# A change to a kernel

A Trainium2 kernel in raw Bass. Each change is traced through the code before it is run; then its result is given, and at the end why.

## The inputs

From the reference program:

~~~python
kernel_name = 'mk_perceiver_d2_seqx_r8_117eb7'
~~~

The reference program's inputs, by name, type and shape:

~~~text
x: float32 [2, 128, 128]
ctx_1024: float32 [2, 2048, 128]
mask_BxS2_ik0: int32 [2, 2048]
L0_xattn_Wq: float32 [128, 128]
L0_xattn_bq: float32 [128]
L0_xattn_Wk: float32 [128, 128]
L0_xattn_bk: float32 [128]
L0_xattn_Wv: float32 [128, 128]
L0_xattn_bv: float32 [128]
L0_xattn_Wo: float32 [128, 128]
L0_xattn_bo: float32 [128]
L0_attn_Wq: float32 [128, 128]
L0_attn_Wk: float32 [128, 128]
L0_attn_Wv: float32 [128, 128]
L0_attn_Wo: float32 [128, 128]
L0_ffn_Wr: float32 [128, 8]
L0_ffn_br: float32 [8]
L0_ffn_W1: float32 [8, 128, 512]
L0_ffn_b1: float32 [8, 512]
L0_ffn_W2: float32 [8, 512, 128]
L0_ffn_b2: float32 [8, 128]
L1_xattn_Wq: float32 [128, 128]
L1_xattn_Wkv: float32 [128, 256]
L1_xattn_Wproj: float32 [128, 128]
L1_xattn_bproj: float32 [128]
L1_attn_W_in: float32 [128, 512]
L1_attn_b_in: float32 [512]
L1_attn_conv_w: float32 [256, 1, 4]
L1_attn_conv_b: float32 [256]
L1_attn_W_bc: float32 [256, 512]
L1_attn_b_bc: float32 [512]
L1_attn_log_decay: float32 [256]
L1_attn_W_out: float32 [256, 128]
L1_attn_b_out: float32 [128]
L1_ffn_w_gate: float32 [512, 128]
L1_ffn_w_up: float32 [512, 128]
L1_ffn_w_down: float32 [128, 512]
~~~

## The kernel

This version passes the check below. Parts that the changes do not touch are left out, as marked.

~~~python
import concourse.bass as bass
from concourse import mybir
from contextlib import ExitStack
import numpy as np
ALU = mybir.AluOpType
ACT = mybir.ActivationFunctionType
AX = mybir.AxisListType
F32 = mybir.dt.float32
BF16 = mybir.dt.bfloat16
I32 = mybir.dt.int32
U32 = mybir.dt.uint32
P = 128
B = 2
H, DH = 16, 8
G = 4
J = H // G
CTX = 2048
NT = CTX // P
NS = 2
E, SLOTS, CAP = 8, 32, 20
HC = 4
# ... lines 22 to 28 stand in the diff
    at, out = 0, {}
    for name, w in widths.items():
        out[name] = (at, at + w)
        at += w
    return out, at
FIRST, FIRST_W = columns(wq=P, wk=P, wv=P, bq=1, bk=1, ctx=B * P)
# ... lines 35 to 41 stand in the diff
FFN, FFN_W = columns(gate=4 * P, up=4 * P, down=4 * P)
def program(nc, d):
    with ExitStack() as ctx:
        def sb(name, shape, dt=F32):
            return ctx.enter_context(nc.sbuf_tensor(name, shape, dt))
# ... lines 47 to 49 left out
        def sem(name):
            if name not in made:
                made[name] = ctx.enter_context(nc.semaphore(name))
            return made[name]
        X = sb("X", [P, B, P])
        first = sb("first", [P, FIRST_W])
        const = sb("const", [P, CONST_W])
# ... lines 57 to 59 left out
        rows = sb("rows", [1, ROWS_W])
        moe = sb("moe", [P, MOE_W])
# ... lines 62 to 64 left out
        scanw = sb("scanw", [P, SCAN_W])
        ffn = sb("ffn", [P, FFN_W])
        mask = sb("mask", [B * NT, P], I32)
        def part(t, table, name):
            a, b = table[name]
            return t[:, a:b]
        def tile(t, b):
            return t[:, b * P:(b + 1) * P]
        ident = part(const, CONST, "ident")
        identb = part(constb, CONSTB, "ident")
# ... lines 75 to 81 stand in the diff
        mv = sb("mv", [P, B, 2])
        veps = sb("veps", [P, B])
        rstd = sb("rstd", [P, B])
        xn = sb("xn", [P, B, P])
# ... lines 86 to 91 left out
        KB = sb("KB", [P, B, J, P])
# ... lines 93 to 98 left out
        PT = sb("PT", [P, 4, NS * J, P])
# ... lines 100 to 137 left out
        lg = sb("lg", [P, B, E])
        lmax = sb("lmax", [P, B])
        lsum = sb("lsum", [P, B])
        prob = sb("prob", [P, B, E])
        top = sb("top", [P, B, 8])
        topi = sb("topi", [P, B, 8], U32)
        topf = sb("topf", [P, B, 2])
        oh1 = sb("oh1", [P, B, E])
# ... lines 146 to 152 stand in the diff
        buf = sb("buf", [P, E, B, SLOTS])
# ... lines 154 to 168 stand in the diff
        wmean = sb("wmean", [P, 3])
        wscale = sb("wscale", [P, 3])
        wtmp = sb("wtmp", [P, HC * P])
        wq3 = sb("wq3", [P, 3, HC * P], BF16)
        amax = sb("amax", [P, B])
        sx = sb("sx", [P, B])
        fx = sb("fx", [P, B])
        ch = sb("ch", [P, B])
        kk = sb("kk", [P, B])
        kd = sb("kd", [P, B])
        qf = sb("qf", [P, B, P])
        xq = sb("xq", [P, B, P], BF16)
        xqT = sb("xqT", [P, B * P], BF16)
        thf = PT[:, 0, :, :].rearrange("p j k -> p (j k)").rearrange("p (b n) -> p b n", b=B)
        hm = PT[:, 1, :, :].rearrange("p j k -> p (j k)").rearrange("p (b n) -> p b n", b=B)
        hq = sb("hq", [P, B, HC * P], BF16)
        hqT = sb("hqT", [P, B, HC, P], BF16)
        hmax = sb("hmax", [P, B])
        sh = sb("sh", [P, B])
        S = ps("S", [P, 4, 512])
        T = ps("T", [P, 2, 512])
        O = ps("O", [P, 512])
        D = ps("D", [P, 512])
        block = ctx.enter_context(nc.Block())
        @block.sync
        def _(e):
            e.dma_start(X[:, :, :], d["x"].rearrange("b t c -> t b c")).then_inc(sem("x_in"), 16)
            e.dma_start(first[:, :], d["first"]).then_inc(sem("first_in"), 16)
            e.dma_start(mask[:, :], d["mask"].rearrange("b (j k) -> (b j) k", k=P)).then_inc(sem("mask_in"), 16)
            e.dma_start(rows[:, :], d["rows"]).then_inc(sem("rows_in"), 16)
# ... lines 199 to 201 left out
            e.dma_start(moe[:, :], d["moe"]).then_inc(sem("moe_in"), 16)
            for i in range(4):
                e.dma_start(w1[:, 2 * i:2 * i + 2, :], d["w1"][:, 2 * i:2 * i + 2, :]).then_inc(sem(f"w1_in{i}"), 16)
            for i in range(2):
                e.dma_start(w2[:, 16 * i:16 * i + 16, :],
                            d["w2"][:, 16 * i:16 * i + 16, :]).then_inc(sem(f"w2_in{i}"), 16)
            e.dma_start(scanw[:, :], d["scanw"]).then_inc(sem("scan_in"), 16)
# ... lines 209 to 226 left out
            for b in range(B):
                e.wait_ge(sem("x_out"), b + 1)
                e.dma_start(d["out"][b], X[:, b, :]).then_inc(sem("stored"), 16)
            e.wait_ge(sem("stored"), 32)
        @block.gpsimd
# ... lines 232 to 238 stand in the diff
                e.memset(t[tuple([slice(None)] * n)], 0.0).then_inc(sem("pool_zero"), 1)
# ... lines 240 to 245 stand in the diff
                    e.tensor_tensor(rstd[:, b:b + 1], veps[:, b:b + 1], neghalf[:, 0:1], ALU.pow).then_inc(sem("rstd"), 1)
            e.wait_ge(sem("pool_const"), 4)
            power(0)
            power(1)
# ... lines 250 to 255 stand in the diff
                for b in range(B):
                    e.tensor_copy(decay[:, ct, b, 1:P],
                                  avec[:, 2 + ct:3 + ct].to_broadcast([P, P - 1])).then_inc(sem("decay"), 1)
            power(3)
            e.wait_ge(sem("wscale"), 1)
            for m in range(3):
                w = ffn[:, m * HC * P:(m + 1) * HC * P]
                if m:
                    e.wait_ge(sem("w_round"), 3 * m)
                e.tensor_scalar(wtmp[:, :], w, wscale[:, m:m + 1], MAGIC, ALU.mult, ALU.add).then_inc(sem("w_round"), 1)
                e.wait_ge(sem("w_round"), 3 * m + 1)
# ... lines 267 to 274 stand in the diff
            e.wait_ge(sem("const_in"), 16)
            e.activation(constb[:, :], const[:, 0:CONSTB_W], ACT.Copy).then_inc(sem("constb"), 1)
            def queries(p, b, source, bias=None):
                for g in range(G):
                    last = e.activation(QZ[:, b, g, :], source, ACT.Identity, scale=group[:, g:g + 1],
                                        bias=0.0 if bias is None else bias[:, g:g + 1])
                last.then_inc(sem(p + "qt"), 1)
            def softmax(p, ns, between=None):
                def exps(i):
                    e.wait_ge(sem(p + "shifted"), i + 1)
                    t = PR[:, i % 4, 0:ns * J, :]
# ... lines 286 to 301 left out
            def xn_transposed(n, b):
                e.wait_ge(sem("xn_t"), B * n + b + 1)
                e.activation(tile(xnT, b), T[:, b, 0:P], ACT.Copy).then_inc(sem("xnT"), 1)
# ... lines 305 to 329 left out
            e.activation(lg[:, :, :], lg[:, :, :], ACT.Exp).then_inc(sem("C_exp"), 1)
# ... lines 331 to 335 left out
            e.activation(avec[:, 0:2], part(scanw, SCAN, "ld"), ACT.Exp).then_inc(sem("decay_exp"), 1)
# ... lines 337 to 341 left out
            e.activation(combT[:, :, :, :].rearrange("p b h t -> p (b h t)"), D[:, :], ACT.Copy).then_inc(sem("C_cts"), 1)
            e.wait_ge(sem("ffn_in"), 16)
            for m in range(3):
                if m:
                    e.wait_ge(sem("wabs"), m)
                e.activation(wjunk[:, :], ffn[:, m * HC * P:(m + 1) * HC * P], ACT.Abs,
                             accum_out=wabs[:, m:m + 1]).then_inc(sem("wabs"), 1)
            for i in range(4):
                e.wait_ge(sem("C_hb"), i + 1)
                t = hid[:, 2 * i:2 * i + 2, :, :]
                e.activation(t, t, ACT.Relu).then_inc(sem("C_h"), 1)
            for b in range(B):
                xn_transposed(3, b)
            for b in range(B):
                e.wait_ge(sem("D_q"), b + 1)
                queries("D_", b, T[:, b, P:2 * P])
            softmax("D_", NS)
            with e.If(e.value_load(most[0:1, 0:1], min_val=0, max_val=NT) > NS):
                for b in range(B):
                    n = e.value_load(cnti[0:1, b:b + 1], min_val=0, max_val=NT)
                    with e.Fori(0, NT) as i:
                        with e.If(n > i):
                            e.wait_ge(sem(f"g_shift{b}"), i + 1)
                            e.activation(gal[:, :], gal[:, :], ACT.Exp)
                            t = PR[:, 0:2, :, :].rearrange("p a j k -> p (a j k)")
# ... lines 367 to 374 stand in the diff
            for ct in range(2):
# ... lines 376 to 389 stand in the diff
                e.activation(thf[:, b, :], S[:, 2 * b, :], ACT.Tanh, scale=ch[:, b:b + 1]).then_inc(sem("F_th"), 1)
            for b in range(B):
                e.wait_ge(sem("F_hqt"), b + 1)
                e.activation(hqT[:, b, :, :].rearrange("p h t -> p (h t)"),
                             T[:, b, :].bitcast(BF16)[:, 0:HC * P], ACT.Copy).then_inc(sem("F_hqs"), 1)
        @block.vector
        def _(e):
            count = [0]
            def link(ins):
# ... lines 399 to 410 stand in the diff
                e.tensor_scalar(veps[:, b:b + 1], mv[:, b, 1:2], EPS, None, ALU.add).then_inc(sem("veps"), 1)
            def normalise(n, b):
                e.wait_ge(sem("rstd"), B * n + b + 1)
                e.tensor_scalar(xn[:, b, :], X[:, b, :], mv[:, b, 0:1], rstd[:, b:b + 1], ALU.subtract,
                                ALU.mult).then_inc(sem("xn"), 1)
            def softmax(p, ns, scale_by=None, between=(), early=None):
                def shift(i):
                    g = i % G
                    k = g if ns == 1 else 2 * (g % 2)
                    sc = S[:, k:k + ns, :].rearrange("p s (j k) -> p s j k", j=J)
# ... lines 421 to 428 left out
                    e.tensor_tensor(PR[:, i % 4, 0:ns * J, :].rearrange("p (s j) k -> p s j k", s=ns), sc, m,
                                    ALU.subtract).then_inc(sem(p + "shifted"), 1)
# ... lines 431 to 449 left out
                            work()
                divide(0, O, 0, G, G)
                divide(1, D, 0, G - 1, 2 * G - 1)
# ... lines 453 to 464 stand in the diff
                normalise(n, 1)
            e.wait_ge(sem("x_in"), 16)
            e.wait_ge(sem("const_in"), 16)
            e.wait_ge(sem("first_in"), 16)
            e.tensor_scalar(bqs[:, :], group, part(first, FIRST, "bq"), None, ALU.mult).then_inc(sem("bqs"), 1)
            def k_of_A():
                e.wait_ge(sem("const_in"), 16)
                e.wait_ge(sem("A_k"), 1)
                for b in range(B):
                    e.scalar_tensor_tensor(KB[:, b, :, :], O[:, b * P:(b + 1) * P].unsqueeze(1).to_broadcast([P, J, P]),
                                           part(first, FIRST, "bk"), delta.unsqueeze(2).to_broadcast([P, J, P]),
                                           ALU.add, ALU.mult).then_inc(sem("A_kb"), 1)
            def kept_tiles():
# ... lines 478 to 480 left out
                e.tensor_scalar(actv[:, :], part(const, CONST, "tile")[0:B * NT], act32[:, 0:1], None, ALU.mult).then_inc(sem("act"), 1)
                e.tensor_scalar(actb[:, :], part(const, CONST, "batch")[0:B * NT], act32[:, 0:1], None, ALU.mult).then_inc(sem("act"), 1)
# ... lines 483 to 511 left out
            def rotate(b):
                banks = (S[:, 0, :], S[:, 2, :]) if b == 0 else (O, D)
                for k, (bank, name, out) in enumerate(zip(banks, ("B_k", "B_q"), (KT[:, :], QT[:, b, :]))):
# ... lines 515 to 518 left out
                    if k == 0:
                        link(last)
                        e.tensor_tensor(KB[:, b, :, :], KT[:, :].unsqueeze(1).to_broadcast([P, J, P]),
                                        delta.unsqueeze(2).to_broadcast([P, J, P]), ALU.mult).then_inc(sem("B_kb"), 1)
# ... lines 523 to 526 left out
            def decay_vector():
                e.wait_ge(sem("decay_exp"), 1)
                link(e.tensor_scalar(avec[:, 0:2], avec[:, 0:2], 1.0, None, ALU.add))
                e.reciprocal(avec[:, 2:4], avec[:, 0:2]).then_inc(sem("avec"), 1)
            def keys_of_D():
                for b in range(B):
                    for s in range(NS):
# ... lines 534 to 537 left out
                        e.tensor_scalar(biasS[0:1, t, :], keepS[:, t, :], 1.0, -NEG, ALU.subtract, ALU.mult)\
                            .then_inc(sem("D_bias"), 1)
                e.wait_ge(sem("D_k"), 1)
                for t in range(B * NS):
                    e.tensor_tensor(KBx[:, t, :, :], O[:, t * P:(t + 1) * P].unsqueeze(1).to_broadcast([P, J, P]),
                                    delta.unsqueeze(2).to_broadcast([P, J, P]), ALU.mult).then_inc(sem("D_kb"), 1)
            second_batch("B_", 2)
            e.wait_ge(sem("C_logits"), 1)
            L = S[:, 2, 0:B * E].rearrange("p (b e) -> p b e", b=B)
            link(e.tensor_reduce(lmax[:, :], L, AX.X, ALU.max))
# ... lines 548 to 579 stand in the diff
            for i in range(4):
                e.wait_ge(sem("C_hp"), i + 1)
                e.tensor_tensor(hid[:, 2 * i:2 * i + 2, :, :].rearrange("p e h s -> p (e h) s"),
# ... lines 583 to 595 stand in the diff
                n = e.value_load(cnti[0:1, b:b + 1], min_val=0, max_val=NT)
                e.memset(gm[:, :], NEG).then_inc(sem(f"g_kvs{b}"), 1)
                e.memset(gV[:, :, DH:DH + 1], 1.0)
                e.memset(gacc[:, :, :], 0.0).then_inc(sem(f"g_acc{b}"), 1)
                e.drain()
                with e.Fori(0, NT) as i:
                    with e.If(n > i):
# ... lines 603 to 605 left out
                        e.tensor_scalar(gbias[0:1, :], gkeep[:, :], 1.0, -NEG, ALU.subtract, ALU.mult)
# ... lines 607 to 623 left out
                        for half in range(2):
                            e.wait_ge(sem(f"g_t{b}"), 2 * i + (half + 1))
                            e.tensor_copy(PT[:, half, :, :].rearrange("p j k -> p (j k)"),
                                          T[:, :, :].rearrange("p a n -> p (a n)")).then_inc(sem(f"g_ts{b}"), 1)
# ... lines 628 to 631 left out
                        e.tensor_tensor(gacc[:, :, :], gsc[:, :, :],
                                        S[:, 0, 0:H * (DH + 1)].rearrange("p (h d) -> p h d", h=H), ALU.add)\
                            .then_inc(sem(f"g_acc{b}"), 1)
                        e.drain()
                e.reciprocal(grd[:, :], gacc[:, :, DH])
                e.drain()
                e.scalar_tensor_tensor(gpad[:, :, 0:DH], gacc[:, :, 0:DH], nanf[:, b:b + 1],
                                       grd[:, :].unsqueeze(2).to_broadcast([P, H, DH]), ALU.mult, ALU.mult)\
                    .then_inc(sem(f"g_pad{b}"), 1)
                e.wait_ge(sem(f"g_back{b}"), 1)
                e.tensor_copy(ON[:, b, :, :].rearrange("p g q -> p (g q)"), O[:, :]).then_inc(sem(f"g_on{b}"), 1)
            softmax("D_", NS, nanf)
# ... lines 644 to 713 stand in the diff
                e.scalar_tensor_tensor(X[:, b, :], (O, D)[b][:, 0:P], kd[:, b:b + 1], X[:, b, :], ALU.mult, ALU.add)\
                    .then_inc(sem("x_out"), 1)
        @block.tensor
        def _(e):
            def mm(out, lhsT, rhs, start=True, stop=True):
                return e.matmul(out, lhsT, rhs, start=start, stop=stop, skip_group_check=True)
            def norm_t(n, b):
                e.wait_ge(sem("xn"), B * n + b + 1)
                e.transpose(T[:, b, 0:P], xn[:, b, :], ident).then_inc(sem("xn_t"), 1)
            def softmax(p, ns, kb, v, bias, early=None):
# ... lines 724 to 752 left out
                def pv(i):
                    b, g = divmod(i, G)
                    e.wait_ge(sem(p + "pt"), (i + 1) * ns)
                    bank, c = (O, g) if b == 0 else (D, g)
# ... lines 757 to 759 left out
                    if i == B * G - 1:
                        e.wait_ge(sem(p + "on"), 1)
                        bank, c = O, 0
# ... lines 763 to 780 left out
            def project(p, b, wo, brow):
                if brow is not None:
                    mm(S[:, b, 0:P], ones[0:1, :], brow, stop=False)
                for g in range(G):
                    e.wait_ge(sem(p + "on"), b + 1 if g < G - 1 or b == 0 else 3)
                    last = mm(S[:, b, 0:P], ON[:, b, g, :], wo[:, g * P:(g + 1) * P],
                              start=(g == 0 and brow is None), stop=(g == G - 1))
                last.then_inc(sem(p + "out"), 1)
            def causal(out, t):
                mm(out, identb, part(constb, CONSTB, "causal").unsqueeze(1).to_broadcast([P, J, P]), stop=False)
            def kept(out, t):
                mm(out, onesb[:, :], biasS[:, t, :].unsqueeze(1).to_broadcast([P, J, P]), stop=False)
            def keep_warm(n):
                for _ in range(n):
                    mm(S[:, 3, :].rearrange("p (j k) -> p j k", j=J), onesb[:, :],
                       onesb[:, :].unsqueeze(1).to_broadcast([P, J, P]))
            e.wait_ge(sem("pool_const"), 4)
            keep_warm(WARM[0])
            e.wait_ge(sem("first_in"), 16)
            fctx = part(first, FIRST, "ctx")
            mm(O[:, 0:B * P], part(first, FIRST, "wk"), fctx).then_inc(sem("A_k"), 1)
            e.wait_ge(sem("rows_in"), 16)
            for b in range(B):
                mm(S[:, 1, b * P:(b + 1) * P], tile(fctx, b), part(first, FIRST, "wv"), stop=False)
                mm(S[:, 1, b * P:(b + 1) * P], ones[0:1, :], part(rows, ROWS, "bv"), start=False).then_inc(sem("A_v"), 1)
# ... lines 806 to 808 left out
            for b in range(B):
                e.wait_ge(sem("xnT"), b + 1)
                mm(T[:, b, P:2 * P], part(first, FIRST, "wq"), tile(xnT, b)).then_inc(sem("A_q"), 1)
            e.wait_ge(sem("constb"), 1)
            e.wait_ge(sem("act"), 2)
            mm(D[0:1, 0:B * NT], actv[:, :], ident[0:B * NT, 0:B * NT])
            mm(D[:, B * NT:B * NT + B], ones[0:B * NT, :], actb[:, :]).then_inc(sem("act_t"), 1)
            def project_A(b):
# ... lines 817 to 822 stand in the diff
            e.wait_ge(sem("self_in"), 16)
            for b in range(B):
                norm_t(1, b)
                e.wait_ge(sem("xnT"), B + b + 1)
                banks = (S[:, 0, :], S[:, 2, :]) if b == 0 else (O, D)
                for bank, names, done in zip(banks, (("wk", "wks"), ("wq", "wqs")), ("B_k", "B_q")):
                    for k, w in enumerate(names):
                        last = mm(bank[:, k * P:(k + 1) * P], part(selfw, SELF, w), tile(xnT, b))
                    last.then_inc(sem(done), 1)
# ... lines 832 to 837 stand in the diff
            e.wait_ge(sem("moe_in"), 16)
            for b in range(B):
                norm_t(2, b)
                e.wait_ge(sem("xnT"), 2 * B + b + 1)
                mm(S[:, 2, b * E:(b + 1) * E], tile(xnT, b), part(moe, MOE, "wr"), stop=False)
                last = mm(S[:, 2, b * E:(b + 1) * E], ones[0:1, :], part(rows, ROWS, "br"), start=False)
            last.then_inc(sem("C_logits"), 1)
            e.wait_ge(sem("cross_in"), 16)
            e.wait_ge(sem("ctxS_in"), 16 * B * NS)
            mm(O[:, :], part(cross, CROSS, "wk"), ctxS[:, :, :].rearrange("p s k -> p (s k)")).then_inc(sem("D_k"), 1)
# ... lines 848 to 861 stand in the diff
                    q = 2 * b + h
                    last = e.transpose(D[:, q * P:(q + 1) * P],
                                       comb[:, b * E + 4 * h:b * E + 4 * h + 4, :].rearrange("p e s -> p (e s)"), ident)
            last.then_inc(sem("C_ct"), 1)
            e.wait_ge(sem("C_bufs"), 2)
            for i in range(4):
                e.wait_ge(sem(f"w1_in{i}"), 16)
                for k in range(2 * HC):
                    ex, hc = 2 * i + k // HC, k % HC
                    last = mm(S[:, i, k * B * SLOTS:(k + 1) * B * SLOTS], w1[:, ex, hc * P:(hc + 1) * P],
# ... lines 872 to 895 stand in the diff
            keep_warm(WARM[3])
            for b in range(B):
                norm_t(3, b)
            for b in range(B):
                e.wait_ge(sem("xnT"), 3 * B + b + 1)
                mm(T[:, b, P:2 * P], part(cross, CROSS, "wq"), tile(xnT, b)).then_inc(sem("D_q"), 1)
            e.wait_ge(sem("D_bias"), B * NS)
            def general(b):
                n = e.value_load(cnti[0:1, b:b + 1], min_val=0, max_val=NT)
                with e.Fori(0, NT) as i:
                    with e.If(n > i):
# ... lines 907 to 909 left out
                        mm(T[:, 0, P:2 * P], gctx[:, :], part(cross, CROSS, "wv")).then_inc(sem(f"g_kv{b}"), 1)
# ... lines 911 to 934 left out
            softmax("D_", NS, KBx, VX, kept)
# ... lines 936 to 939 left out
            for b in range(B):
                project("D_", b, part(cross, CROSS, "wo"), part(rows, ROWS, "bproj"))
            keep_warm(WARM[4])
            for b in range(B):
# ... lines 944 to 951 stand in the diff
                for kt in range(2):
                    last = mm(T[:, ct, 0:B * P], wbc[:, kt * 512 + ct * P:kt * 512 + (ct + 1) * P], su[:, kt, :],
                              start=(kt == 0), stop=(kt == 1))
                last.then_inc(sem("E_b"), 1)
            for ct in range(2):
                for kt in range(2):
# ... lines 958 to 971 stand in the diff
            e.wait_ge(sem("w_round"), 9)
            for b in range(B):
                mm(S[:, 2 * b, :], tile(xqT, b), wq3[:, 0, :]).then_inc(sem("F_gate"), 1)
                mm(S[:, 2 * b + 1, :], tile(xqT, b), wq3[:, 1, :]).then_inc(sem("F_gate"), 1)
            for b in range(B):
                e.wait_ge(sem("F_hq"), b + 1)
                for hc in range(HC):
                    last = e.transpose(T[:, b, :].bitcast(BF16)[:, hc * P:(hc + 1) * P], hq[:, b, hc * P:(hc + 1) * P], identb)
# ... lines 980 to 1004 left out
def layout(i):
# ... lines 1006 to 1025 left out
    a["first"] = pack(FIRST, FIRST_W, dict(
        wq=i["L0_xattn_Wq"].T, wk=i["L0_xattn_Wk"].T, wv=i["L0_xattn_Wv"].T, bq=i["L0_xattn_bq"][:, None],
        bk=i["L0_xattn_bk"][:, None], ctx=ctxT[:, :, 0:P].reshape(P, B * P)))
    a["const"] = constants()
    a["woA"] = heads(i["L0_xattn_Wo"].T).reshape(P, G, P)
    wqT, wkT = i["L0_attn_Wq"].T, i["L0_attn_Wk"].T
# ... lines 1032 to 1038 stand in the diff
    a["w1"] = i["L0_ffn_W1"].transpose(1, 0, 2)
    a["w2"] = i["L0_ffn_W2"].reshape(E * HC, P, P).transpose(1, 0, 2)
    a["cross"] = pack(CROSS, CROSS_W, dict(wq=i["L1_xattn_Wq"], wk=i["L1_xattn_Wkv"][:, 0:P],
                                           wv=i["L1_xattn_Wkv"][:, P:2 * P], wo=heads(i["L1_xattn_Wproj"])))
    a["scanw"] = pack(SCAN, SCAN_W, dict(
        win=i["L1_attn_W_in"], bin=cols(i["L1_attn_b_in"], 4), cw=tiles(i["L1_attn_conv_w"][:, 0, :], 2),
        cb=cols(i["L1_attn_conv_b"], 2), bbc=cols(i["L1_attn_b_bc"], 4), ld=cols(i["L1_attn_log_decay"], 2),
        wout=tiles(i["L1_attn_W_out"], 2), wbc=tiles(i["L1_attn_W_bc"], 2)))
    a["ffn"] = pack(FFN, FFN_W, dict(gate=i["L1_ffn_w_gate"].T, up=i["L1_ffn_w_up"].T,
                                     down=tiles(np.ascontiguousarray(i["L1_ffn_w_down"].T), 4)))
# ... lines 1049 to 1060 left out
~~~

## The check

Each version is built for the chip and then run in the instruction-level simulator with its race detector on. The run must end, and the outputs must be finite and agree with the reference within bounds. A version can fail by a data race, a semaphore race, a deadlock, NaN or inf, wrong values, a read of memory that it has not written, or a refusal by the build. The simulator fills memory that was never written with NaN and refuses most reads of bytes that still belong to an earlier tile.

## Change 1, to the kernel above

~~~diff
--- before.py
+++ after.py
@@ -22,7 +22,7 @@
 EPS = 1e-5
 SCALE = DH ** -0.5
 NEG = -1e30
-WARM = (9, 8, 8, 8, 8)
+WARM = (9, 8, 8, 8, 8, 0, 0, 4, 4, 6)
 ZEROED = 13
 MAGIC = 1.5 * 2 ** 23
 def columns(**widths):
@@ -35,7 +35,7 @@
 CONST, CONST_W = columns(ident=P, causal=P, before=P, cos=P, sin=P, delta=J, slot=SLOTS, tile=1, batch=B, expert=E, group=G)
 CONSTB, CONSTB_W = columns(ident=P, causal=P, before=P)
 SELF, SELF_W = columns(wq=P, wqs=P, wk=P, wks=P, wv=P, wo=G * P)
-ROWS, ROWS_W = columns(bv=P, bo=P, br=E, bproj=P, bout=P)
+ROWS, ROWS_W = columns(bv=P, bo=P, br=E, bproj=P, bout=P, cb=P)
 MOE, MOE_W = columns(wr=E, b1=E * HC, b2=2 * P)
 CROSS, CROSS_W = columns(wq=P, wk=P, wv=P, wo=G * P)
 SCAN, SCAN_W = columns(win=4 * P, bin=4, cw=8, cb=2, bbc=4, ld=2, wout=2 * P, wbc=8 * P)
@@ -75,7 +75,7 @@
         delta = part(const, CONST, "delta")
         group = part(const, CONST, "group")
         ones = sb("ones", [P, P])
-        twos = sb("twos", [1, P])
+        fours = sb("fours", [1, P])
         onesb = sb("onesb", [P, P], BF16)
         neghalf = sb("neghalf", [P, B])
         stats = sb("stats", [P, B, 6])
@@ -146,7 +146,8 @@
         oh = sb("oh", [P, B, E])
         ohb = sb("ohb", [P, B, E], BF16)
         gates = sb("gates", [P, B, E])
-        eq = sb("eq", [P, B * E, SLOTS])
+        far = sb("far", [P, B, E])
+        place = sb("place", [P, B, E])
         disp = sb("disp", [P, B * E, SLOTS])
         comb = sb("comb", [P, B * E, SLOTS])
         combT = sb("combT", [P, B, 2, P])
@@ -154,15 +155,16 @@
         hid = PR[:, 0:2, :, :].rearrange("p a j k -> p (a j k)").rearrange("p (e h s) -> p e h s", e=E, h=HC)
         ysb = sb("ysb", [P, B, 2, P])
         upad = sb("upad", [P, 2, B, P + 3])
-        conv = sb("conv", [P, 2, B, P])
+        conv = sb("conv", [P, B, P])
         th = sb("th", [P, 2, B * P])
         su = sb("su", [P, 2, B * P])
         thg = sb("thg", [P, 2, B * P])
         bT = sb("bT", [P, 2, B * P])
-        cT = sb("cT", [P, 2, B * P])
         st = sb("st", [P, 2, B * P])
         decay = sb("decay", [P, 2, B, P])
         avec = sb("avec", [P, 4])
+        taps = sb("taps", [P, 4, P])
+        bbc2 = sb("bbc2", [P, 2])
         bgh = sb("bgh", [P, 2])
         wabs = sb("wabs", [P, 3])
         wjunk = sb("wjunk", [P, HC * P])
@@ -232,7 +234,7 @@
         def _(e):
             e.memset(neghalf[:, :], -0.5).then_inc(sem("pool_const"), 1)
             e.memset(ones[:, :], 1.0).then_inc(sem("pool_const"), 1)
-            e.memset(twos[:, :], 2.0).then_inc(sem("pool_const"), 1)
+            e.memset(fours[:, :], 4.0).then_inc(sem("pool_const"), 1)
             e.memset(onesb[:, :], 1.0).then_inc(sem("pool_const"), 1)
             for t in (VA, VB, VX, upad, decay, gpad, OD, gV, biasS, gbias):
                 n = len(t.shape)
@@ -240,6 +242,9 @@
             e.wait_ge(sem("pool_zero"), 3)
             for t in (VA, VB, VX):
                 e.memset(t[:, :, :, DH:DH + 1], 1.0).then_inc(sem("pool_zero"), 1)
+            def power_both(n):
+                e.wait_ge(sem("veps"), B * (n + 1))
+                e.tensor_tensor(rstd[:, :], veps[:, :], neghalf[:, :], ALU.pow).then_inc(sem("rstd"), B)
             def power(n):
                 for b in range(B):
                     e.wait_ge(sem("veps"), B * n + b + 1)
@@ -250,6 +255,10 @@
             power(2)
             e.wait_ge(sem("scan_in"), 16)
             e.tensor_scalar(bgh[:, :], part(scanw, SCAN, "bin")[:, 2:4], 0.5, None, ALU.mult).then_inc(sem("bgh"), 1)
+            e.tensor_scalar(bbc2[:, :], part(scanw, SCAN, "bbc")[:, 2:4], 2.0, None, ALU.mult).then_inc(sem("bgh"), 1)
+            for k in range(4):
+                e.tensor_scalar(taps[:, k, :], ident, part(scanw, SCAN, "cw")[:, 4 + k:5 + k], None, ALU.mult)\
+                    .then_inc(sem("taps"), 1)
             e.wait_ge(sem("avec"), 1)
             e.wait_ge(sem("pool_zero"), 5)
             for ct in range(2):
@@ -267,8 +276,8 @@
                 e.tensor_scalar(wtmp[:, :], wtmp[:, :], MAGIC, 1.0, ALU.subtract, ALU.min).then_inc(sem("w_round"), 1)
                 e.wait_ge(sem("w_round"), 3 * m + 2)
                 e.tensor_scalar(wq3[:, m, :], wtmp[:, :], -1.0, None, ALU.max).then_inc(sem("w_round"), 1)
-            power(4)
-            power(5)
+            power_both(4)
+            power_both(5)
         @block.scalar
         def _(e):
             e.dma_start(const[:, :], d["const"]).then_inc(sem("const_in"), 16)
@@ -367,8 +376,8 @@
                             e.activation(t, t, ACT.Exp).then_inc(sem(f"g_exp{b}"), 1)
             for b in range(B):
                 xn_transposed(4, b)
-            for ct in range(2):
-                e.wait_ge(sem("E_u"), ct + 1)
+            for k, ct in enumerate((1, 0)):
+                e.wait_ge(sem("E_u"), k + 1)
                 e.activation(upad[:, ct, :, 3:P + 3], S[:, ct, 0:B * P].rearrange("p (b t) -> p b t", b=B),
                              ACT.Identity, bias=part(scanw, SCAN, "bin")[:, ct:ct + 1]).then_inc(sem("E_up"), 1)
             e.wait_ge(sem("bgh"), 1)
@@ -376,14 +385,11 @@
                 e.wait_ge(sem("E_g"), ct + 1)
                 e.activation(thg[:, ct, :], S[:, 2 + ct, 0:B * P], ACT.Tanh, scale=0.5,
                              bias=bgh[:, ct:ct + 1]).then_inc(sem("E_thg"), 1)
-            for ct in range(2):
-                e.wait_ge(sem("E_conv"), ct + 1)
-                e.activation(th[:, ct, :], conv[:, ct, :, :].rearrange("p b t -> p (b t)"), ACT.Tanh,
-                             scale=0.5).then_inc(sem("E_th"), 1)
-            for ct in range(2):
-                e.wait_ge(sem("E_c"), ct + 1)
-                e.activation(cT[:, ct, :], (O, D)[ct][:, 0:B * P], ACT.Identity, scale=0.5,
-                             bias=part(scanw, SCAN, "bbc")[:, 2 + ct:3 + ct]).then_inc(sem("E_cs"), 1)
+            e.wait_ge(sem("E_convp"), 1)
+            e.activation(th[:, 1, :], T[:, 0, 0:B * P], ACT.Tanh, scale=0.5).then_inc(sem("E_th"), 1)
+            e.wait_ge(sem("E_conv"), 1)
+            e.activation(th[:, 0, :], conv[:, :, :].rearrange("p b t -> p (b t)"), ACT.Tanh,
+                         scale=0.5).then_inc(sem("E_th"), 1)
             for b in range(B):
                 e.wait_ge(sem("F_gate"), 2 * b + 1)
                 e.wait_ge(sem("F_ch"), 1)
@@ -399,12 +405,13 @@
                 count[0] += 1
                 ins.then_inc(sem("dve_step"), 1)
                 e.wait_ge(sem("dve_step"), count[0])
-            def residual(p, b, half=False):
+            def step(ins):
+                count[0] += 1
+                ins.then_inc(sem("dve_step"), 1)
+                return count[0]
+            def residual(p, b):
                 e.wait_ge(sem(p + "out"), b + 1)
-                if half:
-                    link(e.scalar_tensor_tensor(X[:, b, :], S[:, b, 0:P], 0.5, X[:, b, :], ALU.mult, ALU.add))
-                else:
-                    link(e.tensor_tensor(X[:, b, :], X[:, b, :], S[:, b, 0:P], ALU.add))
+                link(e.tensor_tensor(X[:, b, :], X[:, b, :], S[:, b, 0:P], ALU.add))
             def moments(b):
                 link(e.bn_stats(stats[:, b, :], X[:, b, :]))
                 link(e.bn_aggr(mv[:, b, :], stats[:, b, :]))
@@ -453,12 +460,27 @@
                 if early:
                     early()
                 divide(1, O, G - 1, G, 2 * G)
-            def first_batch(p, half=False):
-                residual(p, 0, half)
+            def first_batch(p):
+                residual(p, 0)
                 moments(0)
-            def second_batch(p, n, half=False, meanwhile=None):
+            def both_batches(p, n, factor=None):
+                e.wait_ge(sem(p + "out"), B)
+                if factor is None:
+                    link(e.tensor_tensor(X[:, :, :], X[:, :, :], S[:, 0:B, 0:P], ALU.add))
+                else:
+                    link(e.scalar_tensor_tensor(X[:, :, :], S[:, 0:B, 0:P], factor, X[:, :, :], ALU.mult, ALU.add))
+                for b in range(B):
+                    last = e.bn_stats(stats[:, b, :], X[:, b, :])
+                link(last)
+                for b in range(B):
+                    last = e.bn_aggr(mv[:, b, :], stats[:, b, :])
+                link(last)
+                e.tensor_scalar(veps[:, :], mv[:, :, 1], EPS, None, ALU.add).then_inc(sem("veps"), B)
+                for b in range(B):
+                    normalise(n, b)
+            def second_batch(p, n, meanwhile=None):
                 normalise(n, 0)
-                residual(p, 1, half)
+                residual(p, 1)
                 moments(1)
                 if meanwhile:
                     meanwhile()
@@ -548,32 +570,39 @@
             e.tensor_tensor(lg[:, :, :], L, lmax[:, :].unsqueeze(2).to_broadcast([P, B, E]), ALU.subtract)\
                 .then_inc(sem("C_lg"), 1)
             e.wait_ge(sem("C_exp"), 1)
+            for b in range(B):
+                last = e.max(top[:, b, :], lg[:, b, :])
+            link(last)
+            for b in range(B):
+                last = e.max_index(topi[:, b, :], top[:, b, :], lg[:, b, :])
+            link(last)
+            e.tensor_copy(topf[:, :, :], topi[:, :, 0:2])
             link(e.tensor_reduce(lsum[:, :], lg[:, :, :], AX.X, ALU.add))
+            ex = part(const, CONST, "expert")
+            for b in range(B):
+                e.tensor_scalar(oh1[:, b, :], ex, topf[:, b, 0:1], None, ALU.is_equal)
             link(e.reciprocal(lmax[:, :], lsum[:, :]))
-            link(e.tensor_tensor(prob[:, :, :], lg[:, :, :], lmax[:, :].unsqueeze(2).to_broadcast([P, B, E]), ALU.mult))
-            for b in range(B):
-                last = e.max(top[:, b, :], prob[:, b, :])
-            link(last)
-            for b in range(B):
-                last = e.max_index(topi[:, b, :], top[:, b, :], prob[:, b, :])
-            link(last)
-            link(e.tensor_copy(topf[:, :, :], topi[:, :, 0:2]))
-            ex = part(const, CONST, "expert")
-            for b in range(B):
-                last = e.tensor_scalar(oh1[:, b, :], ex, topf[:, b, 0:1], None, ALU.is_equal)
-            link(last)
+            for b in range(B):
+                e.scalar_tensor_tensor(ohb[:, b, :], ex, topf[:, b, 1:2], oh1[:, b, :], ALU.is_equal, ALU.add)\
+                    .then_inc(sem("C_oh"), 1)
+            e.tensor_tensor(prob[:, :, :], lg[:, :, :], lmax[:, :].unsqueeze(2).to_broadcast([P, B, E]), ALU.mult)
             for b in range(B):
                 last = e.scalar_tensor_tensor(oh[:, b, :], ex, topf[:, b, 1:2], oh1[:, b, :], ALU.is_equal, ALU.add)
             link(last)
-            e.tensor_copy(ohb[:, :, :], oh[:, :, :]).then_inc(sem("C_oh"), 1)
+            e.tensor_scalar(far[:, :, :], oh[:, :, :], 1.0, -2.0 * P, ALU.subtract, ALU.mult)
             link(e.tensor_tensor(gates[:, :, :], oh[:, :, :], prob[:, :, :], ALU.mult))
             e.wait_ge(sem("C_cnt"), 1)
-            link(e.tensor_tensor(eq[:, :, :], S[:, 3, 0:B * E].unsqueeze(2).to_broadcast([P, B * E, SLOTS]),
-                                 part(const, CONST, "slot").unsqueeze(1).to_broadcast([P, B * E, SLOTS]), ALU.is_equal))
-            for t, w, done in ((disp, oh, "C_disp"), (comb, gates, "C_comb")):
-                e.tensor_tensor(t[:, :, :], eq[:, :, :],
-                                w[:, :, :].rearrange("p b e -> p (b e)").unsqueeze(2).to_broadcast([P, B * E, SLOTS]),
-                                ALU.mult).then_inc(sem(done), 1)
+            link(e.tensor_tensor(place[:, :, :], S[:, 3, 0:B * E].rearrange("p (b e) -> p b e", b=B), far[:, :, :], ALU.add))
+            def over_slots(t, b):
+                return t[:, b, :].unsqueeze(2).to_broadcast([P, E, SLOTS])
+            for b in range(B):
+                e.tensor_tensor(disp[:, b * E:(b + 1) * E, :], over_slots(place, b),
+                                part(const, CONST, "slot").unsqueeze(1).to_broadcast([P, E, SLOTS]), ALU.is_equal)\
+                    .then_inc(sem("C_disp"), 1)
+            e.wait_ge(sem("C_disp"), B)
+            for b in range(B):
+                e.tensor_tensor(comb[:, b * E:(b + 1) * E, :], disp[:, b * E:(b + 1) * E, :], over_slots(gates, b), ALU.mult)\
+                    .then_inc(sem("C_comb"), 1)
             keys_of_D()
             decay_vector()
             b1 = part(moe, MOE, "b1")
@@ -583,13 +612,14 @@
                                 S[:, i, :].rearrange("p (q s) -> p q s", q=2 * HC),
                                 b1[:, 2 * HC * i:2 * HC * (i + 1)].unsqueeze(2).to_broadcast([P, 2 * HC, B * SLOTS]),
                                 ALU.add).then_inc(sem("C_hb"), 1)
-            e.wait_ge(sem("C_y"), 1)
-            e.tensor_tensor(ysb[:, :, :, :].rearrange("p b h c -> p b (h c)"), O[:, :].rearrange("p (b n) -> p b n", b=B),
-                            part(moe, MOE, "b2").unsqueeze(1).to_broadcast([P, B, 2 * P]), ALU.add).then_inc(sem("C_ys"), 1)
+            for b in range(B):
+                e.wait_ge(sem("C_y"), b + 1)
+                e.tensor_tensor(ysb[:, b, :, :].rearrange("p h c -> p (h c)"), (O, D)[b][:, 0:2 * P],
+                                part(moe, MOE, "b2"), ALU.add).then_inc(sem("C_ys"), 1)
             first_batch("C_")
             def weight_scales():
                 e.wait_ge(sem("F_wsum"), 1)
-                link(e.tensor_scalar(wmean[:, :], D[:, 0:3], 1.0 / (HC * P * P), EPS, ALU.mult, ALU.max))
+                link(e.tensor_scalar(wmean[:, :], T[:, 0, 0:3], 1.0 / (HC * P * P), EPS, ALU.mult, ALU.max))
                 e.reciprocal(wscale[:, :], wmean[:, :]).then_inc(sem("wscale"), 1)
             second_batch("C_", 3, meanwhile=weight_scales)
             def general(b):
@@ -644,70 +674,69 @@
             with e.If(e.value_load(most[0:1, 0:1], min_val=0, max_val=NT) > NS):
                 for b in range(B):
                     general(b)
-            first_batch("D_")
-            second_batch("D_", 4)
+            both_batches("D_", 4)
             cw, cb = part(scanw, SCAN, "cw"), part(scanw, SCAN, "cb")
-            for ct in range(2):
-                e.wait_ge(sem("E_up"), ct + 1)
-                link(e.tensor_scalar(conv[:, ct, :, :], upad[:, ct, :, 3:P + 3], cw[:, 4 * ct + 3:4 * ct + 4],
-                                     cb[:, ct:ct + 1], ALU.mult, ALU.add))
-                for k in range(3):
-                    ins = e.scalar_tensor_tensor(conv[:, ct, :, :], upad[:, ct, :, k:k + P],
-                                                 cw[:, 4 * ct + k:4 * ct + k + 1], conv[:, ct, :, :], ALU.mult, ALU.add)
-                    if k < 2:
-                        link(ins)
-                    else:
-                        ins.then_inc(sem("E_conv"), 1)
-            for ct in range(2):
-                e.wait_ge(sem("E_th"), ct + 1)
-                e.scalar_tensor_tensor(su[:, ct, :], th[:, ct, :], 1.0, conv[:, ct, :, :].rearrange("p b t -> p (b t)"),
-                                       ALU.add, ALU.mult).then_inc(sem("E_su"), 1)
+            e.wait_ge(sem("E_up"), 2)
+            link(e.tensor_scalar(conv[:, :, :], upad[:, 0, :, 3:P + 3], cw[:, 3:4], cb[:, 0:1], ALU.mult, ALU.add))
+            for k in range(3):
+                ins = e.scalar_tensor_tensor(conv[:, :, :], upad[:, 0, :, k:k + P], cw[:, k:k + 1], conv[:, :, :],
+                                             ALU.mult, ALU.add)
+                if k < 2:
+                    link(ins)
+                else:
+                    ins.then_inc(sem("E_conv"), 1)
+            convs = (T[:, 0, 0:B * P], conv[:, :, :].rearrange("p b t -> p (b t)"))
+            for k, ct in enumerate((1, 0)):
+                e.wait_ge(sem("E_th"), k + 1)
+                e.scalar_tensor_tensor(su[:, ct, :], th[:, ct, :], 1.0, convs[k], ALU.add, ALU.mult).then_inc(sem("E_su"), 1)
             e.wait_ge(sem("decay"), 4)
+            e.wait_ge(sem("E_thg"), 2)
+            e.wait_ge(sem("bgh"), 2)
             for ct in range(2):
                 e.wait_ge(sem("E_b"), ct + 1)
                 link(e.tensor_scalar(bT[:, ct, :], T[:, ct, 0:B * P], 0.5, part(scanw, SCAN, "bbc")[:, ct:ct + 1],
                                      ALU.mult, ALU.add))
                 link(e.tensor_tensor_scan(st[:, ct, :], decay[:, ct, :, :].rearrange("p b t -> p (b t)"), bT[:, ct, :],
                                           0.0, ALU.mult, ALU.add))
-            e.wait_ge(sem("E_thg"), 2)
-            e.wait_ge(sem("E_cs"), 2)
-            link(e.scalar_tensor_tensor(thg[:, :, :], thg[:, :, :], 1.0, cT[:, :, :], ALU.add, ALU.mult))
-            e.tensor_tensor(su[:, :, :], thg[:, :, :], st[:, :, :], ALU.mult).then_inc(sem("E_y"), 1)
-            first_batch("E_", half=True)
-            second_batch("E_", 5, half=True)
+                link(e.scalar_tensor_tensor(thg[:, ct, :], thg[:, ct, :], 1.0, st[:, ct, :], ALU.add, ALU.mult))
+            for ct in range(2):
+                e.wait_ge(sem("E_c"), ct + 1)
+                e.scalar_tensor_tensor(su[:, ct, :], (O, D)[ct][:, 0:B * P], bbc2[:, ct:ct + 1], thg[:, ct, :], ALU.add,
+                                       ALU.mult).then_inc(sem("E_y"), 1)
+            both_batches("E_", 5, 0.25)
             e.wait_ge(sem("xn"), 12)
-            def quantise(ins3, src, peak, scale, factor, tmp, out):
-                link(e.tensor_scalar(peak, peak, EPS, None, ALU.max))
-                link(e.reciprocal(scale, peak))
-                e.tensor_scalar(factor, peak, 1.0 / 127.0, None, ALU.mult)
-                link(e.tensor_scalar(scale, scale, 127.0, None, ALU.mult))
-                for k, (t, s) in enumerate(zip(tmp, src)):
-                    last = e.tensor_scalar(t, s, scale[:, k:k + 1], MAGIC, ALU.mult, ALU.add)
-                link(last)
-                for t in tmp:
-                    last = e.tensor_scalar(t, t, MAGIC - 128.0, MAGIC + 127.0, ALU.max, ALU.min)
-                link(last)
-                for t, o in zip(tmp, out):
-                    last = e.tensor_scalar(o, t, MAGIC, None, ALU.subtract)
-                return last
+            def quantise(src, peak, factor, scale, tmp, out, done):
+                link(e.tensor_scalar(factor, peak, EPS, 1.0 / 127.0, ALU.max, ALU.mult))
+                link(e.reciprocal(scale, factor))
+                rounded = [step(e.tensor_scalar(tmp[:, b, :], src[:, b, :], scale[:, b:b + 1], MAGIC, ALU.mult, ALU.add))
+                           for b in range(B)]
+                for b in range(B):
+                    e.wait_ge(sem("dve_step"), rounded[b])
+                    e.tensor_scalar(out[:, b, :], tmp[:, b, :], MAGIC, 127.0, ALU.subtract, ALU.min).then_inc(sem(done), 1)
             link(e.tensor_reduce(amax[:, :], xn[:, :, :], AX.X, ALU.max, apply_absolute_value=True))
-            quantise(None, [xn[:, b, :] for b in range(B)], amax[:, :], sx[:, :], fx[:, :],
-                     [qf[:, b, :] for b in range(B)], [xq[:, b, :] for b in range(B)]).then_inc(sem("F_xq"), 1)
+            quantise(xn, amax[:, :], fx[:, :], sx[:, :], qf, xq, "F_xq")
             link(e.tensor_scalar(ch[:, :], fx[:, :], wmean[:, 0:1], 0.5, ALU.mult, ALU.mult))
             link(e.tensor_tensor(kk[:, :], ch[:, :], fx[:, :], ALU.mult))
             e.tensor_scalar(kk[:, :], kk[:, :], wmean[:, 1:2], None, ALU.mult).then_inc(sem("F_ch"), 1)
             e.wait_ge(sem("F_xqt"), 1)
             e.tensor_copy(xqT[:, :], T[:, 0, :].bitcast(BF16)[:, 0:B * P]).then_inc(sem("F_xqs"), 1)
+            silu = []
             for b in range(B):
                 e.wait_ge(sem("F_th"), b + 1)
-                e.wait_ge(sem("F_ch"), 1)
+                silu.append(step(e.scalar_tensor_tensor(hm[:, b, :], thf[:, b, :], 1.0, S[:, 2 * b, :], ALU.add,
+                                                        ALU.mult)))
+            e.wait_ge(sem("F_ch"), 1)
+            product = []
+            for b in range(B):
                 e.wait_ge(sem("F_gate"), 2 * b + 2)
-                link(e.scalar_tensor_tensor(hm[:, b, :], thf[:, b, :], 1.0, S[:, 2 * b, :], ALU.add, ALU.mult))
-                link(e.scalar_tensor_tensor(hm[:, b, :], hm[:, b, :], kk[:, b:b + 1], S[:, 2 * b + 1, :], ALU.mult,
-                                            ALU.mult))
-                link(e.tensor_reduce(hmax[:, b:b + 1], hm[:, b, :], AX.X, ALU.max, apply_absolute_value=True))
-                quantise(None, [hm[:, b, :]], hmax[:, b:b + 1], sh[:, b:b + 1], kd[:, b:b + 1], [thf[:, b, :]],
-                         [hq[:, b, :]]).then_inc(sem("F_hq"), 1)
+                e.wait_ge(sem("dve_step"), silu[b])
+                product.append(step(e.scalar_tensor_tensor(hm[:, b, :], hm[:, b, :], kk[:, b:b + 1],
+                                                           S[:, 2 * b + 1, :], ALU.mult, ALU.mult)))
+            for b in range(B):
+                e.wait_ge(sem("dve_step"), product[b])
+                last = e.tensor_reduce(hmax[:, b:b + 1], hm[:, b, :], AX.X, ALU.max, apply_absolute_value=True)
+            link(last)
+            quantise(hm, hmax[:, :], kd[:, :], sh[:, :], thf, hq, "F_hq")
             link(e.tensor_scalar(kd[:, :], kd[:, :], wmean[:, 2:3], None, ALU.mult))
             for b in range(B):
                 e.wait_ge(sem("F_out"), b + 1)
@@ -817,6 +846,7 @@
                 e.wait_ge(sem("woA_in"), 16)
                 project("A_", b, woA[:, :, :].rearrange("p g c -> p (g c)"), part(rows, ROWS, "bo"))
             e.wait_ge(sem("A_va"), B)
+            keep_warm(WARM[5])
             softmax("A_", 1, KB, VA, causal, early=lambda: project_A(0))
             project_A(1)
             keep_warm(WARM[1])
@@ -832,6 +862,7 @@
                 mm(T[:, b, P:2 * P], tile(xnT, b), part(selfw, SELF, "wv")).then_inc(sem("B_v"), 1)
             def project_B(b):
                 project("B_", b, part(selfw, SELF, "wo"), None)
+            keep_warm(WARM[6])
             softmax("B_", 1, KB, VB, causal, early=lambda: project_B(0))
             project_B(1)
             keep_warm(WARM[2])
@@ -848,14 +879,14 @@
             for t in range(B * NS):
                 last = mm(D[:, t * P:(t + 1) * P], ctxS[:, t, :], part(cross, CROSS, "wv"))
             last.then_inc(sem("D_v"), 1)
-            e.wait_ge(sem("C_oh"), 1)
+            e.wait_ge(sem("C_oh"), B)
             mm(S[:, 3, 0:B * E], part(constb, CONSTB, "before"), ohb[:, :, :].rearrange("p b e -> p (b e)"))\
                 .then_inc(sem("C_cnt"), 1)
-            e.wait_ge(sem("C_disp"), 1)
-            for b in range(B):
+            for b in range(B):
+                e.wait_ge(sem("C_disp"), b + 1)
                 mm(T[:, b, 0:E * SLOTS], xn[:, b, :], disp[:, b * E:(b + 1) * E, :].rearrange("p e s -> p (e s)"))\
                     .then_inc(sem("C_buf"), 1)
-            e.wait_ge(sem("C_comb"), 1)
+            e.wait_ge(sem("C_comb"), B)
             e.wait_ge(sem("D_va"), B * NS)
             for b in range(B):
                 for h in range(2):
@@ -872,24 +903,24 @@
                               buf[:, ex, :, :].rearrange("p b s -> p (b s)"))
                 last.then_inc(sem("C_hp"), 1)
             e.wait_ge(sem("D_kb"), B * NS)
-            for h in range(2):
-                e.wait_ge(sem("C_h"), 2 * h + 2)
-                e.wait_ge(sem(f"w2_in{h}"), 16)
-                for b in range(B):
-                    q = 2 * b + h
+            e.wait_ge(sem("wabs"), 3)
+            mm(T[:, 0, 0:3], ones[:, :], wabs[:, :]).then_inc(sem("F_wsum"), 1)
+            e.wait_ge(sem("C_cts"), 1)
+            for b in range(B):
+                for h in range(2):
+                    if b == 0:
+                        e.wait_ge(sem("C_h"), 2 * h + 2)
+                        e.wait_ge(sem(f"w2_in{h}"), 16)
                     for hc in range(HC):
                         for j in range(4):
                             ex = 4 * h + j
-                            last = e.matmul(O[32 * j:32 * j + 32, q * P:(q + 1) * P],
+                            last = e.matmul((O, D)[b][32 * j:32 * j + 32, h * P:(h + 1) * P],
                                             hid[:, ex, hc, b * SLOTS:(b + 1) * SLOTS], w2[:, ex * HC + hc, :],
                                             start=(hc == 0), stop=(hc == HC - 1), tile_position=(0, 32 * j),
                                             skip_group_check=True)
-            last.then_inc(sem("C_y"), 1)
-            e.wait_ge(sem("wabs"), 3)
-            e.wait_ge(sem("C_cts"), 1)
-            mm(D[:, 0:3], ones[:, :], wabs[:, :]).then_inc(sem("F_wsum"), 1)
-            e.wait_ge(sem("C_ys"), 1)
-            for b in range(B):
+                last.then_inc(sem("C_y"), 1)
+            for b in range(B):
+                e.wait_ge(sem("C_ys"), b + 1)
                 for h in range(2):
                     last = mm(S[:, b, 0:P], combT[:, b, h, :], ysb[:, b, h, :], start=(h == 0), stop=(h == 1))
                 last.then_inc(sem("C_out"), 1)
@@ -944,8 +975,17 @@
                 norm_t(4, b)
             e.wait_ge(sem("xnT"), 5 * B)
             win = part(scanw, SCAN, "win")
-            for ct in range(4):
+            for ct in (1, 0, 2, 3):
                 mm(S[:, ct, 0:B * P], tile(win, ct), xnT[:, :]).then_inc(sem("E_u" if ct < 2 else "E_g"), 1)
+            e.wait_ge(sem("taps"), 4)
+            for b in range(B):
+                mm(T[:, 0, b * P:(b + 1) * P], part(rows, ROWS, "cb"), ones[0:1, :], start=(b == 0), stop=False)
+            e.wait_ge(sem("E_up"), 1)
+            for k in range(4):
+                last = mm(T[:, 0, 0:B * P].rearrange("p (b t) -> p b t", b=B), taps[:, k, :], upad[:, 1, :, k:k + P],
+                          start=False, stop=(k == 3))
+            last.then_inc(sem("E_convp"), 1)
+            keep_warm(WARM[7])
             wbc = part(scanw, SCAN, "wbc")
             for ct in range(2):
                 e.wait_ge(sem("E_su"), 2)
@@ -958,14 +998,16 @@
                     last = mm((O, D)[ct][:, 0:B * P], wbc[:, kt * 512 + (2 + ct) * P:kt * 512 + (3 + ct) * P], su[:, kt, :],
                               start=(kt == 0), stop=(kt == 1))
                 last.then_inc(sem("E_c"), 1)
-            e.wait_ge(sem("E_y"), 1)
+            keep_warm(WARM[8])
+            e.wait_ge(sem("E_y"), 2)
             wout = part(scanw, SCAN, "wout")
             for b in range(B):
                 for kt in range(2):
                     mm(S[:, b, 0:P], su[:, kt, b * P:(b + 1) * P], wout[:, kt * P:(kt + 1) * P], start=(kt == 0), stop=False)
-                mm(S[:, b, 0:P], twos[0:1, :], part(rows, ROWS, "bout"), start=False).then_inc(sem("E_out"), 1)
-            e.wait_ge(sem("F_xq"), 1)
-            for b in range(B):
+                mm(S[:, b, 0:P], fours[0:1, :], part(rows, ROWS, "bout"), start=False).then_inc(sem("E_out"), 1)
+            keep_warm(WARM[9])
+            for b in range(B):
+                e.wait_ge(sem("F_xq"), b + 1)
                 last = e.transpose(T[:, 0, :].bitcast(BF16)[:, b * P:(b + 1) * P], xq[:, b, :], identb)
             last.then_inc(sem("F_xqt"), 1)
             e.wait_ge(sem("F_xqs"), 1)
@@ -1032,7 +1074,8 @@
     a["selfw"] = pack(SELF, SELF_W, dict(wq=wqT, wqs=wqT[:, swap], wk=wkT, wks=wkT[:, swap], wv=i["L0_attn_Wv"].T,
                                          wo=heads(i["L0_attn_Wo"].T)))
     a["rows"] = pack(ROWS, ROWS_W, dict(bv=i["L0_xattn_bv"], bo=i["L0_xattn_bo"], br=i["L0_ffn_br"],
-                                        bproj=i["L1_xattn_bproj"], bout=i["L1_attn_b_out"]), 1)
+                                        bproj=i["L1_xattn_bproj"], bout=i["L1_attn_b_out"],
+                                        cb=i["L1_attn_conv_b"][P:2 * P]), 1)
     b1 = i["L0_ffn_b1"].reshape(E, HC, P).transpose(2, 0, 1).reshape(P, E * HC)
     b2 = np.repeat(i["L0_ffn_b2"].reshape(2, 4, P).transpose(1, 0, 2), 32, axis=0).reshape(P, 2 * P)
     a["moe"] = pack(MOE, MOE_W, dict(wr=i["L0_ffn_Wr"], b1=b1, b2=b2))
~~~

### Trace

**Step 1. The hunks in order.**
- Constants: `WARM` grows to ten entries (indices 5 and 6 are 0, 7 and 8 are 4, 9 is 6). `ROWS` gains `cb`.
- Buffers: `twos` becomes `fours`; `eq` and `cT` go; `far`, `place`, `taps` and `bbc2` come; `conv` loses its `ct` dimension.
- Pool: `fours` memset, `power_both` (semaphores `veps`, `rstd`), `bbc2` and four `taps`, then `power_both(4)` and `(5)`.
- Scalar: `E_u` order becomes (1, 0); th 1 reads `T[:, 0, 0:256]`; the `cT` activations go.
- Vector: `step`, `both_batches`, routing rewritten through `place`, `ysb` per batch from `O` and `D`, `weight_scales` reads `T[:, 0, 0:3]`, scan and quantise rewritten.
- Tensor: warm calls 5 to 9, `C_oh`/`C_disp`/`C_comb` counts, `F_wsum` moved to `T` bank 0, `C_y` split over `O` and `D`, a tap convolution into `T[:, 0]`, `E_y` count 2, `F_xq` per batch.
- Layout: `cb` packed in `rows`.

**Step 2. Norm counts.** Does `veps` reach the waits of `power_both`? Norms 0 to 3 give 2 each, so 8. `both_batches("D_", 4)` adds `B` = 2 for 10, and `power_both(4)` waits `B * (n + 1)` = 10. Norm 5 gives 12. `rstd` rises 8 to 10, and `normalise(4, b)` waits 9 and 10. The counts meet. The new `wait_ge(sem("veps"), 10)` has one source, the Vector queue.

**Step 3. Routing.** `max` now runs on `lg` after the exponential, unscaled; dividing by a positive sum keeps the order. `topf` is written, then `link(e.tensor_reduce(lsum...))`, a later instruction on the in-order Vector queue, is waited on before `oh1` reads `topf`. `oh1` is followed by `link(e.reciprocal(...))` before `ohb` reads it. `ohb` raises `C_oh` twice and the Tensor queue waits `B`. `far` is 0 for a chosen expert and 256 otherwise ((0-1) * -256), so `place` misses every slot for an unchosen one. `disp` takes `C_disp` to 1 and 2; Tensor waits `b + 1`, and `comb` waits 2. This part holds.

**Step 4. `F_wsum` in `T` bank 0.** Formerly the sums sat in `D[:, 0:3]`; now:
`mm(T[:, 0, 0:3], ones[:, :], wabs[:, :]).then_inc(sem("F_wsum"), 1)`.
The earlier `T` users, the `C_buf` matmuls, are covered by `e.wait_ge(sem("C_bufs"), 2)`. So is the write safe on its front side? Yes, by that line.

What about the back side: who writes `T[:, 0, 0:128]` next, and does it wait for the Vector read? Tensor order after the sum: the `C_y` groups, `C_out`, `keep_warm(WARM[3])`, then `norm_t(3, 0)`:
`e.wait_ge(sem("xn"), B * n + b + 1)` with n = 3, b = 0 gives 7, then `e.transpose(T[:, b, 0:P], xn[:, b, :], ident)` writes `T[:, 0, 0:128]`.

**Step 5. When `xn` reaches 7.** Vector order: `first_batch("C_")`, then `second_batch("C_", 3, meanwhile=weight_scales)`. Its body is `normalise(n, 0)`, `residual(p, 1)`, `moments(1)`, then `meanwhile()`. `normalise(3, 0)` increments `xn` to 7. Only after the batch 1 add, `bn_stats`, `bn_aggr` and the `veps` step does `weight_scales` issue
`link(e.tensor_scalar(wmean[:, :], T[:, 0, 0:3], ...))`.
Nothing on the Tensor queue waits on `wscale`, `veps` or a later Vector step between `xn` = 7 and the transpose. `keep_warm(WARM[3])` takes time but orders nothing and needs no wait of its own. The transpose therefore overwrites columns 0 to 2 with no edge from the read, and the read has several linked Vector operations ahead of it. The sum would probably be gone already. The same physical bank would also be touched by TensorE write and VectorE read; the Trainium skill's PSUM page says the chip does not arbitrate such a meeting and raises a collision.

In the old code bank `D` was free until `D_` work, so the move is what opens this.

**Step 6. The `C_y` split.** `D` is written for batch 1 after `C_cts`, which follows the Scalar copy of `D` into `combT`. `O` is written after `D_kb` = 4, the last Vector reads of `O`. `ysb` reads follow `C_y` 1 and 2. These orders hold.

**Step 7. `keep_warm(WARM[7])`, four matmuls.** `keep_warm` writes `S[:, 3, :]`, the whole bank. Just before, `for ct in (1, 0, 2, 3)` put `S[:, 3, 0:256]` there, and the Scalar queue reads it by `e.activation(thg[:, ct, :], S[:, 2 + ct, 0:B * P], ...)` at ct = 1, after both `upad` activations. Which Tensor wait covers that read? Before the warm call only `taps` at 4 and `E_up` at 1 are waited on. `E_up` = 1 comes from the first `upad` activation, ahead of the second one and of both `thg` activations. So bank 3 is overwritten with no order against the read: a second race.

**Step 8. The rest of the scan.** The tap group starts with `start=(b == 0)` and then accumulates in bank 0 of `T`: b = 1 overwrites its columns because their bits are clear. The E_b matmuls into `T[:, 0]` wait `E_su` 2, after the last Vector read of the convolution there. With th at 0.5 and `su` doubled, `bbc2` doubled, and `fours` with 0.25, the scale factors agree. `keep_warm(WARM[8])` and `(9)` write bank 3 after `E_su` 2; `su` need not follow the second `thg`, so the first of these adds no cover. Quantise rounding is per batch with `F_xq` 1 and 2, which matches.

**Step 9. Weighing.** No count mismatch or illegal operand shows in the printed lines. The first fault met is the unordered transpose into `T[:, 0, 0:128]` against the read of `T[:, 0, 0:3]`; it would also give wrong `wmean` values, but the missing order is what a race detector reports first. The `S` bank 3 overwrite is a second, independent one. The forecast is a data race.

Verdict before the run: it fails with a data race (chance of passing: 3 in 100).

### Result

The version failed with a data race.

~~~text
PsumBankConflict: PSUM bank conflict (core 0): DVE READ(T) and the earlier PE WRITE(T) both use PSUM bank 4, partitions 0-31, and nothing orders them: the earlier instruction is PE instruction #354 and engine DVE is only synchronized with PE instructions through #345.
Prior Instruction I-1757 :  PE Matmult wait:S[xn]>=7 out=[dt.float32@T_set:[[1024, 128], [1, 128]]] in=[dt.float32@const_set:[[691, 128], [1, 128]], dt.float32@xn_set:[[256, 128], [1, 128]]] start_tensor_calc=True stop_tensor_calc=True is_transpose=True tile_size=(128, 128) tile_position=(0, 0)  update:S[xn_t]++1
Current Instruction I-949 : DVE TensorScalarPtr wait:S[F_wsum]>=1 out=[dt.float32@wmean_set:[[3, 128], [1, 3]]] in=[dt.float32@T_set:[[1024, 128], [1, 3]], 0.0000152587890625, 0.00001] op0=AluOpType.mult reverse0=False op1=AluOpType.max reverse1=False apply_transpose=False is_tensor_scalar_addr=False is_scalar_tensor_tensor=False is_tensor_tensor_scan=False negate_second_output=False  update:S[dve_step]++1
~~~

## Trying a fix

Steps 4 and 5: PE #354 is the `xn>=7` transpose, while DVE's `wmean` read is synchronized only through #345. Bank 1 is rewritten only after `xn` = 8, behind that read. Step 7's overwrite needs `E_thg`; `su[:, 0, :]`, rewritten at `E_c` 1, needs `E_c` 2.

~~~diff
--- before.py
+++ after.py
@@ -620,5 +620,5 @@
             def weight_scales():
                 e.wait_ge(sem("F_wsum"), 1)
-                link(e.tensor_scalar(wmean[:, :], T[:, 0, 0:3], 1.0 / (HC * P * P), EPS, ALU.mult, ALU.max))
+                link(e.tensor_scalar(wmean[:, :], T[:, 1, 0:3], 1.0 / (HC * P * P), EPS, ALU.mult, ALU.max))
                 e.reciprocal(wscale[:, :], wmean[:, :]).then_inc(sem("wscale"), 1)
             second_batch("C_", 3, meanwhile=weight_scales)
@@ -701,5 +701,5 @@
                 link(e.scalar_tensor_tensor(thg[:, ct, :], thg[:, ct, :], 1.0, st[:, ct, :], ALU.add, ALU.mult))
             for ct in range(2):
-                e.wait_ge(sem("E_c"), ct + 1)
+                e.wait_ge(sem("E_c"), 2)
                 e.scalar_tensor_tensor(su[:, ct, :], (O, D)[ct][:, 0:B * P], bbc2[:, ct:ct + 1], thg[:, ct, :], ALU.add,
                                        ALU.mult).then_inc(sem("E_y"), 1)
@@ -905,5 +905,5 @@
             e.wait_ge(sem("D_kb"), B * NS)
             e.wait_ge(sem("wabs"), 3)
-            mm(T[:, 0, 0:3], ones[:, :], wabs[:, :]).then_inc(sem("F_wsum"), 1)
+            mm(T[:, 1, 0:3], ones[:, :], wabs[:, :]).then_inc(sem("F_wsum"), 1)
             e.wait_ge(sem("C_cts"), 1)
             for b in range(B):
@@ -986,4 +986,5 @@
                           start=False, stop=(k == 3))
             last.then_inc(sem("E_convp"), 1)
+            e.wait_ge(sem("E_thg"), 2)
             keep_warm(WARM[7])
             wbc = part(scanw, SCAN, "wbc")
~~~

The batch 1 transpose waits for `xn` at 8, which Vector raises after the linked `wmean` read, so bank 1 needs no new wait. `E_thg` reaches 2 from matmuls already issued, and both `E_c` groups precede the `E_y` wait, so neither added order closes a cycle. `C_bufs` at 2 still frees bank 1 first. Counts and space stay the same. The remaining risk is a further fault hidden in the rewritten scan, quantiser or left-out lines; a pass is more likely. Chance of passing: 82 in 100.

The patched version passed the check.

The run confirms that the patched version passes; it was not run on a chip. Moving the sums to `T[:, 1, 0:3]` cures the reported fault. The added `E_thg` and `E_c` waits close two pairs seen only by reading, and no run tested them alone. Waiting for `E_c` at 2 gives up overlap of the first `su` write with the second group; a separate output buffer would keep it. That `C_bufs` frees bank 1 rests on left-out lines.

## Why change 1 failed

A Tensor wait covers a Vector read only if its count is raised after that read; here that nothing orders the pair comes from the message and the code. Before the change the sums lay in `D`, which `norm_t(3, b)` does not write. A chip would be harmed: the sums can be overwritten, and the Trainium skill's PSUM page calls simultaneous PE write and Vector read of one bank and quadrant an unarbitrated hardware error.

The trace in hindsight. The forecast was right. One clause of step 8 is false: `su` does follow the second `thg`, because `E_su` needs `E_th`, which the Scalar queue raises only after both `thg` activations, so `E_su` at 2 orders `keep_warm(WARM[8])` behind the read of `S[:, 3, 0:256]`. Steps 4 and 5 decided it. Step 4's front side rests partly on left-out lines that raise `C_bufs`. The failing run stopped at this pair, so step 7's `S[:, 3, :]` overwrite was never reported; by the code it stands, and the patched version orders it with the `E_thg` wait. Step 8 missed another unordered pair, also never reported: after `E_c` reaches 1 the Vector queue writes `su[:, 0, :]`, while the `ct` = 1 matmuls may still read it. The patched version waits for 2 there.

To carry over. When a small PSUM result moves to another bank, find that bank's next Tensor write and check that some wait at or before it on the Tensor queue can be met only after the read; a count raised by an earlier instruction on the reader's queue does not show that.
